# Causal attention, then two layers of local attention with gated feed-forward

A Trainium2 kernel in raw Bass, and a series of changes to it. Each change is traced through the code, then its result is given.

`causal_attention` writes its states to DRAM, and `local_layers` runs two layers over them, each with an attention loop over tiles and a feed-forward loop. In the attention loop the tensor engine handles tile `t` while it projects queries, keys and values of tile `f + 1` and stacks its queries and keys. PSUM holds `F`, `S`, `T` and `O`; ScalarE copies the transposes and the values out as a float32r high part, and VectorE subtracts that from the same PSUM bank to get the low part. Nothing is scheduled automatically: each engine runs its own program, and counting semaphores, with waits written mostly as functions of `t` and `f`, together with the order of each engine's queue, order producers and consumers. Between the loops all five engines pass a drain and a common count in `meet`.

## The inputs

The reference program's inputs, by name, type and shape:

~~~text
L0_attn_x: float32 [8, 1024, 256]
L0_attn_mask: int32 [2, 512]
L0_attn_Wq: float32 [256, 256]
L0_attn_Wk: float32 [256, 256]
L0_attn_Wv: float32 [256, 256]
L0_attn_gq: float32 [16]
L0_attn_bq: float32 [16]
L0_attn_gk: float32 [16]
L0_attn_bk: float32 [16]
L0_attn_Wo: float32 [256, 256]
L0_attn_bo: float32 [256]
L0_ffn_wqkv: float32 [2, 256, 1536]
L0_ffn_q_scale: float32 [2, 64]
L0_ffn_k_scale: float32 [2, 64]
L0_ffn_wo: float32 [2, 512, 256]
L0_ffn_ln_g: float32 [2, 256]
L0_ffn_ln_b: float32 [2, 256]
L0_ffn_w1: float32 [2, 256, 1364]
L0_ffn_b1: float32 [2, 1364]
L0_ffn_w2: float32 [2, 682, 256]
L0_ffn_b2: float32 [2, 256]
~~~

## The kernel

This version passes the check below. Parts that the changes do not touch are left out, as marked.

~~~python
from contextlib import ExitStack
import concourse.bass as bass
from concourse import mybir
F32 = mybir.dt.float32
F32R = mybir.dt.float32r
BF16 = mybir.dt.bfloat16
ALU = mybir.AluOpType
ACT = mybir.ActivationFunctionType
AX = mybir.AxisListType
P = 128
BANK = 512
EPS = 1e-5
LEAD = P
def wait_alone(eng, sem, value, spare):
    eng.wait_ge(sem, value)
    eng.sem_inc(spare, 1)
def causal_attention(nc, x, w_qkv, w_out, ln_g, ln_b, b_out, ident_in, mask_in, x_mid):
    B, L, E = x.shape
    TILES = L // P
    KC = E // P
    D = 16
    GROUPS = 4
    HG = 4
    GW = 3 * HG * D
    QW = HG * D
    CH = BANK // P
    CHUNKS = TILES // CH
    UNITS = CHUNKS * HG * CH
    BLOCKS = CHUNKS * HG
    TCH = sum(-(-(i + 1) // CH) for i in range(TILES)) * HG
    NT = 3
    assert TCH % NT == 0
    with ExitStack() as ctx:
        def sb(name, shape, dt):
            return ctx.enter_context(nc.sbuf_tensor(name, shape, dt))
        def ps(name, shape, dt=F32):
            return ctx.enter_context(nc.psum_tensor(name, shape, dt))
        def sem(name):
            return ctx.enter_context(nc.semaphore(name))
# ... lines 40 to 62 left out
        NP = 2
# ... lines 64 to 75 left out
        S = [ps(f"a_S{i}", [P, 2 * BANK]) for i in range(2)]
        T = [ps(f"a_T{i}", [P, BANK]) for i in range(NT)]
        O = ps("a_O", [P, BANK])
# ... lines 79 to 127 left out
        def v_at(tile, off):
            return v_st[:, tile, :].rearrange("p (h n) -> p h n", h=HG)[:, :, off:off + D]
# ... lines 130 to 187 left out
        def _(pe):
            pe.wait_ge(w_ready, 2 * KC + 4)
            with pe.Fori(0, B) as b:
# ... lines 191 to 198 left out
                with pe.Fori(0, GROUPS) as g:
# ... lines 200 to 230 left out
                    def scores(q):
                        c, j, ii = unit[q]
                        i, r, p = c * CH + ii, j % 2, j // 2
                        w = (i + 1) * P
                        if q == 0:
                            pe.wait_ge(pt_act, n * 4 + 4)
                            pe.wait_ge(pt_dve, n * 4 + 4)
                            pe.wait_ge(v_hi_done, n * 4 + 4)
                            pe.wait_ge(v_lo_done, n * 4 + 4)
                        if q >= 2:
                            pe.wait_ge(exp_done, n * UNITS + q)
                        out = S[q % 2]
                        for k0 in range(0, w, BANK):
                            k1 = min(w, k0 + BANK)
                            pe.matmul(out[:, k0:k1], qT[64 * r:64 * r + 64, p, i * P:(i + 1) * P],
                                      kT[64 * r:64 * r + 64, p, k0:k1], start=True, stop=(k1 < w))
                        pe.matmul(out[:, i * P:w], ident_b[:, :], mask_b[:, :], start=False, stop=True,
                                  ).then_inc(s_done, 1)
                    def turn(q):
                        pe.wait_ge(prob_ok, n * UNITS + q + 1)
                        for z in range(first_tch[q], first_tch[q + 1]):
                            _, k0, k1 = tch[z]
                            if z >= NT:
                                pe.wait_ge(tlo_done, n * TCH + z - NT + 2)
                            for kt in range(k0, k1):
                                t = pe.transpose(T[z % NT][:, (kt - k0) * P:(kt - k0 + 1) * P],
                                                 prob[:, q % NP, kt * P:(kt + 1) * P], ident[:, :])
                            t.then_inc(t_done, 1)
                    def mix(v):
                        c, j = v // HG, v % HG
                        pe.wait_ge(tlo_done, n * TCH + first_tch[CH * v + CH] + 1)
                        if j == 0 and c:
                            pe.wait_ge(olo_done, n * CHUNKS + c + 1)
                        for kt in range((c + 1) * CH):
                            off = max(0, kt - c * CH) * P
                            for a in (pT_hi[:, v % 2], pT_lo):
                                mm = pe.matmul(O[:, off:BANK], v_st[:, kt, j * P:(j + 1) * P], a[:, kt, off:BANK],
                                               start=(j == 0 and kt == 0 and a is not pT_lo),
                                               stop=(j == HG - 1 and kt == (c + 1) * CH - 1 and a is pT_lo))
                        mm.then_inc(pv_done, 1)
                    for q in range(UNITS + 3):
                        if q < UNITS:
# ... lines 273 to 287 left out
        def _(act):
            act.nop().then_inc(exp_done, 1)
            with act.Fori(0, B) as b:
                for m in range(TILES // 2):
                    act.wait_ge(xT_done, b * (TILES // 2) + m + 1)
                    act.activation(xT_hi[:, :, 2 * m * P:(2 * m + 2) * P],
                                   pX[m].rearrange("p (k n) -> p k n", k=KC), ACT.Copy).then_inc(xT_hi_done, 1)
                with act.Fori(0, GROUPS) as g:
                    n = b * GROUPS + g
                    for m in range(TILES // 2):
                        act.wait_ge(qkv_done, n * 4 + m + 1)
                        src = pX[m][:, 0:2 * GW].rearrange("p (i s h d) -> p i s h d", i=2, s=3, h=HG)
                        for s in range(2):
                            act.activation(qk[:, s, 2 * m * HG:(2 * m + 2) * HG, :].rearrange(
                                "p (i h) d -> p i (h d)", i=2), src[:, :, s].rearrange("p i h d -> p i (h d)"),
                                ACT.Copy).then_inc(qk_ready, 1)
                        for i in range(2):
                            t = act.activation(v_at(2 * m + i, 0), src[:, i, 2], ACT.Copy)
# ... lines 306 to 311 left out
                    act.activation(parts[:, 0, :, 0:2, :], qkc[:, 0].unsqueeze(2).broadcast_to([P, TILES * HG, 2, D]),
                                   ACT.Copy).then_inc(part_hi, 1)
                    act.activation(parts[:, 1, :, 0:4:2, :], qkc[:, 1].unsqueeze(2).broadcast_to([P, TILES * HG, 2, D]),
                                   ACT.Copy).then_inc(part_hi, 1)
                    for z in range(0, 8, 2):
                        s, p, c = z // 4, z // 2 % 2, z % 2
                        act.wait_ge(pt_done, n * 8 + z + 1)
                        act.activation((qT, kT)[s][:, p, c * BANK:(c + 1) * BANK], pR[z % 4][:, :],
                                       ACT.Copy).then_inc(pt_act, 1)
                    def expo(q):
                        c, j, ii = unit[q]
                        w = (c * CH + ii + 1) * P
                        act.wait_ge(max_done, n * UNITS + q + 1)
                        if q >= NP:
                            act.wait_ge(t_done, n * TCH + first_tch[q - NP + 1])
                        act.activation(prob[:, q % NP, 0:w], S[q % 2][:, 0:w], ACT.Exp, bias=stats[:, 0, q:q + 1],
                                       accum_out=stats[:, 1, q:q + 1]).then_inc(exp_done, 1)
                    def turned(q):
                        c, j, ii = unit[q]
                        v = q // CH
                        if v >= 2 and ii == 0:
                            act.wait_ge(pv_done, n * BLOCKS + v - 1)
                        for z in range(first_tch[q], first_tch[q + 1]):
                            _, k0, k1 = tch[z]
                            act.wait_ge(t_done, n * TCH + z + 1)
                            act.activation(pT_hi[:, v % 2, k0:k1, ii * P:(ii + 1) * P],
                                           T[z % NT][:, 0:(k1 - k0) * P].rearrange("p (k n) -> p k n", n=P),
                                           ACT.Copy).then_inc(thi_done, 1)
                    def taken(c):
                        act.wait_ge(pv_done, n * BLOCKS + (c + 1) * HG)
                        act.activation(oT_hi[:, bass.ds(g, 1), c * BANK:(c + 1) * BANK], O[:, :],
                                       ACT.Copy).then_inc(ohi_done, 1)
                    for q in range(UNITS + 4):
                        if q < UNITS:
# ... lines 346 to 353 left out
        def _(dve):
            count = [0]
            def chain(ins, base):
                count[0] += 1
                ins.then_inc(link, 1)
                dve.wait_ge(link, base + count[0])
# ... lines 360 to 370 left out
            dve.tensor_tensor(wo_lo[:, :, :], stage[:, 0:GROUPS, :], wo_hi[:, :, :].bitcast(F32),
                              ALU.subtract).then_inc(w_ready, 1)
            dve.tensor_copy(ident_b[:, :], ident[:, :]).then_inc(w_ready, 1)
            dve.wait_ge(d_const[1], 16)
            dve.tensor_copy(mask_b[:, :], mask_f[:, :]).then_inc(w_ready, 1)
# ... lines 376 to 381 left out
            LINKS = 4
            with dve.Fori(0, B) as b:
                for m in range(TILES // 2):
                    dve.wait_ge(xT_hi_done, b * (TILES // 2) + m + 1)
                    dst = slice(2 * m * P, (2 * m + 2) * P)
                    dve.tensor_tensor(xT_lo[:, :, dst], pX[m].rearrange("p (k n) -> p k n", k=KC),
                                      xT_hi[:, :, dst].bitcast(F32), ALU.subtract).then_inc(xT_lo_done, 1)
                with dve.Fori(0, GROUPS) as g:
# ... lines 390 to 402 left out
                    M = 2 * TILES * HG
# ... lines 404 to 435 left out
                    def maximum(q):
                        c, j, ii = unit[q]
                        w = (c * CH + ii + 1) * P
                        dve.wait_ge(s_done, n * UNITS + q + 1)
                        dve.tensor_reduce(stats[:, 0, q:q + 1], S[q % 2][:, 0:w], AX.X, ALU.max,
                                          negate=True).then_inc(max_done, 1)
                    def total(q):
                        dve.wait_ge(exp_done, n * UNITS + q + 2)
                        dve.reciprocal(stats[:, 2, q:q + 1], stats[:, 1, q:q + 1]).then_inc(rec_done, 1)
                    def turned(q):
                        c, j, ii = unit[q]
                        v = q // CH
                        if ii == 0 and v >= 1:
                            dve.wait_ge(pv_done, n * BLOCKS + v)
                        for z in range(first_tch[q], first_tch[q + 1]):
                            _, k0, k1 = tch[z]
                            dve.wait_ge(thi_done, n * TCH + z + 1)
                            dve.tensor_tensor(pT_lo[:, k0:k1, ii * P:(ii + 1) * P],
                                              T[z % NT][:, 0:(k1 - k0) * P].rearrange("p (k n) -> p k n", n=P),
                                              pT_hi[:, v % 2, k0:k1, ii * P:(ii + 1) * P].bitcast(F32),
                                              ALU.subtract).then_inc(tlo_done, 1)
                    def taken(c):
                        dve.wait_ge(ohi_done, n * CHUNKS + c + 1)
                        dve.tensor_tensor(oT_lo[:, bass.ds(g, 1), c * BANK:(c + 1) * BANK], O[:, :],
                                          oT_hi[:, bass.ds(g, 1), c * BANK:(c + 1) * BANK].bitcast(F32),
                                          ALU.subtract).then_inc(olo_done, 1)
# ... lines 462 to 490 left out
def local_layers(nc, xs, B, out, rot, rot_scale, w_qkv, w_out, ident_in, mask_in, ln_gb, w1, b1, w2, b2):
    LAYERS = 2
    L, E = out.shape[1], out.shape[2]
    H, D = 8, 64
    W = H * D
    KC = E // P
    OC = W // P
    TILES = L // P
    U = 4
    TURNS = TILES // U
    assert TURNS == 2
    TL = B * TILES
    NQ = B * TURNS
    HH = H // 2
    HID = w1.shape[3] // 2
    FT = -(-HID // P)
    FR = [min(P, HID - f * P) for f in range(FT)]
    GT = 4
    NG = L // P // GT
    with ExitStack() as ctx:
        def keep(name, shape, dt):
            return ctx.enter_context(nc.sbuf_tensor(name, shape, dt))
        def ps(name, shape, dt=F32):
            return ctx.enter_context(nc.psum_tensor(name, shape, dt))
        def sem(name):
            return ctx.enter_context(nc.semaphore(name))
        ident = keep("l_ident", [P, P], F32)
        ident_b = keep("l_ident_b", [P, P], BF16)
        mask_f = keep("l_mask_f", [P, 3, 2, P], F32)
# ... lines 520 to 540 left out
        F = [ps(f"l_F{i}", [P, BANK]) for i in range(3)]
        S = ps("l_S", [P, HH, 2 * P])
        T = ps("l_T", [P, 2, BANK])
        O = ps("l_O", [P, BANK])
# ... lines 545 to 552 left out
        def sb(name, shape, dt):
            return place.enter_context(nc.sbuf_tensor(name, shape, dt))
# ... lines 555 to 565 left out
        mx = sb("l_mx", [P, 4, H], F32)
        prob = sb("l_prob", [P, H, 2, P], F32)
        pT_hi = sb("l_pT_hi", [P, 2, HH, 2, P], F32R)
        pT_lo = sb("l_pT_lo", [P, 2, HH, 2, P], F32R)
        oT_hi = sb("l_oT_hi", [P, OC, P], F32R)
        oT_lo = sb("l_oT_lo", [P, OC, P], F32R)
# ... lines 572 to 598 left out
        mx_ok = sem("l_mx_ok")
        exp_ok = sem("l_exp_ok")
        ri_ok = sem("l_ri_ok")
        pT_done = sem("l_pT_done")
        pT_hi_ok = sem("l_pT_hi_ok")
        pT_lo_ok = sem("l_pT_lo_ok")
        pv_done = sem("l_pv_done")
        osb_ok = sem("l_osb_ok")
        oT_done = sem("l_oT_done")
# ... lines 608 to 612 left out
        FZ = (F[0], F[1], F[2], F[1])
        FP = (F[1], F[2], F[0])
# ... lines 615 to 629 left out
        A = [F[0], T[:, 0, :]]
        G = [F[1], T[:, 1, :]]
        ZT = [S[:, :, :].rearrange("p h n -> p (h n)")[:, 0:BANK], S[:, :, :].rearrange("p h n -> p (h n)")[:, BANK:]]
        Y = [F[2], O]
# ... lines 634 to 653 left out
        ENGINES = 5
        def meet(eng, k):
            eng.drain().then_inc(phase, 1)
            wait_alone(eng, phase, ENGINES * k, spare)
        def next_tile(q, u):
            return bass.ds(q * U + u + 1, 1) if u < U - 1 else bass.ds(U - q * U, 1)
        block = ctx.enter_context(nc.Block())
        @block.sync
        def _(sp):
            for n, (dst, src) in enumerate([(ident[:, :], ident_in), (mask_f[:, :, :, :], mask_in),
                                            (rot_sb[:, :, :, :], rot)]):
                sp.dma_start(dst, src).then_inc(d_c[n], 16)
            with sp.Fori(0, LAYERS) as l:
                SPLITS = 2 * (2 * KC + KC + 2)
# ... lines 668 to 678 left out
                def load(r, v):
                    sp.dma_start(xt[:, v, :], xs[l, bass.ds(r + 1, P), :]).then_inc(d_x[v], 16)
                    sp.dma_start(h2[:, v, :], xs[l, bass.ds(r, P), P:E]).then_inc(d_h[v], 16)
                def store(r, c, v):
                    sp.wait_ge(y_ok, c + 2)
                    sp.dma_start(xs[2, bass.ds(r + 1, P), :], yb[:, v, :]).then_inc(d_y[v], 16)
                load(LEAD, 0)
                with sp.Fori(0, B) as b:
                    with sp.Fori(0, TURNS) as q:
                        m = (l * B + b) * TURNS + q
                        row = LEAD + b * (L + 1) + q * (U * P)
                        for u in range(U):
                            load(row + ((u + 1) * P if u < U - 1 else U * P + q), (u + 1) % U)
                            store(row + (u - 1) * P if u else row + q - (P + 1), U * m + l + u, u % 2)
                store(LEAD + B * (L + 1) - 1 - P, (l + 1) * TL + l, 0)
                wait_alone(sp, d_y[0], (l + 1) * (TL // 2 + 1) * 16 + 1, spare)
                wait_alone(sp, d_y[1], (l + 1) * (TL // 2) * 16 + 1, spare)
                meet(sp, 2 * l + 1)
                with sp.Fori(0, B) as b:
# ... lines 698 to 722 left out
        def _(pool):
# ... lines 724 to 731 left out
            with pool.Fori(0, LAYERS) as l:
                def front(f, tile, v):
                    wait_alone(pool, kc_ok, f + 1, spare)
                    k3 = kc[:, :].rearrange("p (h d) -> p h d", h=H)
                    def row(z, a, c):
                        return tab[:, tile, z, a:c].broadcast_to([P, H, c - a])
# ... lines 738 to 751 left out
                    pool.tensor_tensor(rn[:, v, 0:H], ss[:, 1, 0:H], half[:, 0:H], ALU.pow).then_inc(rn_ok[0], 1)
                front(l * (TL + 1), slice(0, 1), 0)
                with pool.Fori(0, B) as b:
                    with pool.Fori(0, TURNS) as q:
# ... lines 756 to 780 left out
        def _(pe):
            pe.wait_ge(const_ok, 6 + 2)
            with pe.Fori(0, LAYERS) as l:
                wait_alone(pe, split, (l + 1) * 2 * (3 * KC + 2), spare)
                def turn_x(f, v, loads):
                    pe.wait_ge(d_x[v], 16 * loads)
                    pe.wait_ge(d_h[v], 16 * loads)
                    pe.transpose(T[:, 1, 0:P], xt[:, v, 0:P], ident[:, :])
                    pe.transpose(T[:, 1, P:2 * P], h2[:, v, :], ident[:, :]).then_inc(hT_done, 1)
                def project(f, s):
                    if s == 1:
                        pe.wait_ge(hT_lo_ok, f + 1)
                    elif s == 0:
                        pe.wait_ge(st_lo_ok, 4 * f + 1)
                    else:
                        pe.wait_ge(st_lo_ok, 4 * f + 2)
                    ops = [(a, w, k) for k in range(KC) for a, w in ((hT_hi, wq_hi), (hT_lo, wq_hi), (hT_hi, wq_lo))]
                    for z, (a, w, k) in enumerate(ops):
                        mm = pe.matmul(FP[s][:, :], a[:, k, :], w[:, k, s * W:(s + 1) * W],
                                       start=(z == 0), stop=(z == len(ops) - 1))
                    mm.then_inc(proj_done[s], 1)
                def stack(f, z):
                    s, hf = z // 2, z % 2
                    if z == 0:
                        pe.wait_ge(qr_ok, f + 1)
                        pe.wait_ge(vlo_ok, f + 1)
                    elif z == 1:
                        pe.wait_ge(sq_ok[0], f + 1)
                    elif z == 2:
                        pe.wait_ge(kr_ok, f + 1)
                        pe.wait_ge(sq_ok[1], f + 1)
                    else:
                        pe.wait_ge(st_lo_ok, 4 * f + 3)
                    for h in range(HH):
                        tr = pe.transpose(FZ[z][:, h * P:(h + 1) * P],
                                          qd[:, s, hf * HH + h, :, :].rearrange("p a d -> p (a d)"), ident[:, :])
                    tr.then_inc(qkT_done, 1)
                def scores(t, f, hf, mk):
                    pe.wait_ge(st_lo_ok, 4 * f + 4 + hf)
                    if hf:
                        pe.wait_ge(exp_ok, 4 * t + 2)
                    for h in range(HH):
                        hh = hf * HH + h
                        for z, kk in enumerate((k_hi, k_lo)):
                            pe.matmul(S[:, h, :], q_st[:, hh, :], kk[:, hh].rearrange("p a n -> p (a n)"),
                                      start=(z == 0), stop=False)
                        mm = pe.matmul(S[:, h, :], ident_b[:, :], mk.rearrange("p o a n -> p (o a n)"),
                                       start=False, stop=True)
                    mm.then_inc(s_done, 1)
                def turn_p(t, hf, c):
                    pe.wait_ge(exp_ok, 4 * t + 2 * hf + c + 1)
                    for z in range(4):
                        h, s = 2 * c + z // 2, z % 2
                        tr = pe.transpose(T[:, c, z * P:(z + 1) * P], prob[:, hf * HH + h, s, :], ident[:, :])
                    tr.then_inc(pT_done, 1)
                def mix(t, f, hf):
                    if hf == 0:
                        pe.wait_ge(y_ok, f + 2)
                        pe.wait_ge(vlo_ok, f + 2)
                    for h in range(HH):
                        if h % 2 == 0:
                            pe.wait_ge(pT_lo_ok, 4 * t + 2 * hf + h // 2 + 1)
                        hh = hf * HH + h
                        ops = [(a, v, s) for s in range(2) for a, v in ((pT_hi, v_hi), (pT_hi, v_lo), (pT_lo, v_hi))]
                        for z, (a, v, s) in enumerate(ops):
                            mm = pe.matmul(O[:, hh * D:(hh + 1) * D], a[:, hf, h, s, :], v[:, s, hh, :],
                                           start=(z == 0), stop=(z == len(ops) - 1))
                    mm.then_inc(pv_done, 1)
                def turn_o(t):
                    pe.wait_ge(osb_ok, t + 1)
                    for k in range(OC):
                        tr = pe.transpose(T[:, 0, k * P:(k + 1) * P],
                                          osb[:, 2 * k:2 * k + 2, :].rearrange("p a d -> p (a d)"), ident[:, :])
                    tr.then_inc(oT_done, 1)
                def project_out(c):
                    pe.wait_ge(oT_lo_ok, c + 1)
                    ops = [(a, w, k) for k in range(OC) for a, w in ((oT_hi, wo_hi), (oT_lo, wo_hi), (oT_hi, wo_lo))]
                    for z, (a, w, k) in enumerate(ops):
                        mm = pe.matmul(O[:, 0:E], a[:, k, :], w[:, k, :], start=(z == 0), stop=(z == len(ops) - 1))
                    mm.then_inc(wo_done, 1)
                f = l * (TL + 1)
                turn_x(f, 0, l * (NQ + 1) + 1)
                for s in (1, 0):
                    project(f, s)
                for z in range(4):
                    stack(f, z)
                project(f, 2)
                with pe.Fori(0, B) as b:
                    with pe.Fori(0, TURNS) as q:
                        m = (l * B + b) * TURNS + q
                        for u in range(U):
                            t, f = U * m + u, U * m + l + u
                            turn_x(f + 1, (u + 1) % U, m + 1 if u < U - 1 else m + l + 2)
                            scores(t, f, 0, mask_b[:, bass.ds(q, 1)] if u == 0 else
                                   mask_b[:, 1:2] if u % 2 == 0 else mask_b[:, 2:3])
                            turn_o(t)
                            project(f + 1, 1)
                            project(f + 1, 0)
                            project_out(f)
                            turn_p(t, 0, 0)
                            turn_p(t, 0, 1)
                            scores(t, f, 1, mask_b[:, bass.ds(q, 1)] if u == 0 else
                                   mask_b[:, 1:2] if u % 2 == 0 else mask_b[:, 2:3])
                            stack(f + 1, 0)
                            stack(f + 1, 1)
                            mix(t, f, 0)
                            turn_p(t, 1, 0)
                            project(f + 1, 2)
                            turn_p(t, 1, 1)
                            stack(f + 1, 2)
                            stack(f + 1, 3)
                            mix(t, f, 1)
                turn_o((l + 1) * TL)
                project_out((l + 1) * TL + l)
                meet(pe, 2 * l + 1)
                with pe.Fori(0, B) as b:
                    with pe.Fori(0, NG) as g:
                        m = (l * B + b) * NG + g
                        pe.wait_ge(z_ok, m + 1)
                        for k in range(KC):
                            for t in range(GT):
                                tr = pe.transpose(ZT[k][:, t * P:(t + 1) * P], mz[:, t, k * P:(k + 1) * P], ident[:, :])
                            tr.then_inc(zT_done, 1)
                        pe.wait_ge(zlo_ok, m + 1)
                        for f in range(FT):
# ... lines 906 to 927 left out
        def _(act):
            with act.Fori(0, LAYERS) as l:
                def x_hi(f):
                    act.wait_ge(hT_done, f + 1)
                    act.activation(hT_hi[:, :, :].rearrange("p k n -> p (k n)"), T[:, 1, 0:2 * P],
                                   ACT.Copy).then_inc(hT_hi_ok, 1)
                def o_hi(c):
                    act.wait_ge(oT_done, c + 1)
                    act.activation(oT_hi[:, :, :].rearrange("p k n -> p (k n)"), T[:, 0, :],
                                   ACT.Copy).then_inc(oT_hi_ok, 1)
                def copy_k(f):
                    act.wait_ge(proj_done[1], f + 1)
                    act.activation(kc[:, :], FP[1][:, :], ACT.Copy).then_inc(kc_ok, 1)
                def second(f, s):
                    act.wait_ge((q_first, k_first)[s], f + 1)
                    act.activation(qd[:, s, :, 1, :], qd[:, s, :, 0, :], ACT.Copy).then_inc((qr_ok, kr_ok)[s], 1)
                def square(f, s):
                    if s:
                        act.wait_ge(proj_done[1], f + 1)
                    else:
                        act.wait_ge(q_terms, f + 1)
                    act.activation(sq[:, s * H:(s + 1) * H, :].rearrange("p h d -> p (h d)"), FP[s][:, :],
                                   ACT.Square).then_inc(sq_ok[s], 1)
                def expo(t, hf, v):
                    act.wait_ge(mx_ok, 2 * t + hf + 1)
                    for hh in range(hf * HH, (hf + 1) * HH):
                        e = act.activation(prob[:, hh].rearrange("p a n -> p (a n)"), S[:, hh % HH, :], ACT.Exp,
                                           bias=mx[:, 1, hh:hh + 1], scale=rn[:, v, hh:hh + 1],
                                           accum_out=mx[:, 2, hh:hh + 1])
                        if hh % 2:
                            e.then_inc(exp_ok, 1)
                def p_hi(t, hf, c):
                    act.wait_ge(pT_done, 4 * t + 2 * hf + c + 1)
                    act.activation(pT_hi[:, hf, 2 * c:2 * c + 2].rearrange("p h s n -> p (h s n)"),
                                   T[:, c, :], ACT.Copy).then_inc(pT_hi_ok, 1)
                def stack_hi(f, z, v):
                    s, hf = z // 2, z % 2
                    act.wait_ge(qkT_done, 4 * f + z + 1)
                    hs = slice(hf * HH, (hf + 1) * HH)
                    act.activation(q_st[:, hs, :] if s == 0 else k_hi[:, hs, v, :],
                                   FZ[z][:, :].rearrange("p (h n) -> p h n", h=HH), ACT.Copy).then_inc(st_hi_ok, 1)
                def values_hi(f, v):
                    act.wait_ge(proj_done[2], f + 1)
                    act.activation(v_hi[:, v].rearrange("p h d -> p (h d)"), F[0][:, :], ACT.Copy).then_inc(vhi_ok, 1)
                f = l * (TL + 1)
                x_hi(f)
                copy_k(f)
                for s in (1, 0):
                    square(f, s)
                for z in range(4):
                    if z % 2 == 0:
                        second(f, z // 2)
                    stack_hi(f, z, 0)
                with act.Fori(0, B) as b:
                    with act.Fori(0, TURNS) as q:
                        m = (l * B + b) * TURNS + q
                        for u in range(U):
                            t, f, v = U * m + u, U * m + l + u, (u + 1) % 2
                            x_hi(f + 1)
                            values_hi(f, u % 2)
                            o_hi(f)
                            copy_k(f + 1)
                            expo(t, 0, u % 2)
                            square(f + 1, 1)
                            square(f + 1, 0)
                            second(f + 1, 0)
                            p_hi(t, 0, 0)
                            p_hi(t, 0, 1)
                            stack_hi(f + 1, 0, v)
                            stack_hi(f + 1, 1, v)
                            expo(t, 1, u % 2)
                            p_hi(t, 1, 0)
                            second(f + 1, 1)
                            p_hi(t, 1, 1)
                            stack_hi(f + 1, 2, v)
                            stack_hi(f + 1, 3, v)
                o_hi((l + 1) * TL + l)
                values_hi((l + 1) * TL + l, 0)
                meet(act, 2 * l + 1)
                with act.Fori(0, B) as b:
                    with act.Fori(0, NG) as g:
                        m = (l * B + b) * NG + g
                        act.wait_ge(zT_ok, m * 2 + 2)
                        act.activation(zT_hi[:, :, :], zT[:, :, :], ACT.Copy).then_inc(zhi_ok, 1)
                        for f in range(FT):
                            r = FR[f]
                            act.wait_ge(ag_done, m * FT + f + 1)
                            act.activation(gel[0:r, f % 2, :], G[f % 2][0:r, :], ACT.Gelu,
                                           bias=b1_col[0:r, 1, f:f + 1]).then_inc(gel_ok, 1)
                            act.wait_ge(hid_ok, m * FT + f + 1)
                            act.activation(hid_hi[0:r, f, :], hid[0:r, f % 2, :], ACT.Copy).then_inc(hhi_ok, 1)
                        act.wait_ge(w2_done, (m + 1) * GT)
                meet(act, 2 * l + 2)
        @block.vector
        def _(dve):
            dve.wait_ge(d_c[0], 16)
            dve.tensor_copy(ident_b[:, :], ident[:, :]).then_inc(const_ok, 1)
            dve.wait_ge(d_c[1], 16)
            dve.tensor_copy(mask_b[:, :, :, :], mask_f[:, :, :, :]).then_inc(const_ok, 1)
# ... lines 1027 to 1030 left out
            with dve.Fori(0, LAYERS) as l:
                SPLITS = 2 * (3 * KC + 2)
# ... lines 1033 to 1038 left out
                HW = 3 * W // 2
# ... lines 1040 to 1051 left out
                def x_lo(f):
                    dve.wait_ge(hT_hi_ok, f + 1)
                    dve.tensor_tensor(hT_lo[:, :, :].rearrange("p k n -> p (k n)"), T[:, 1, 0:2 * P],
                                      hT_hi[:, :, :].rearrange("p k n -> p (k n)").bitcast(F32),
                                      ALU.subtract).then_inc(hT_lo_ok, 1)
                def o_lo(c):
                    dve.wait_ge(oT_hi_ok, c + 1)
                    dve.tensor_tensor(oT_lo[:, :, :].rearrange("p k n -> p (k n)"), T[:, 0, :],
                                      oT_hi[:, :, :].rearrange("p k n -> p (k n)").bitcast(F32),
                                      ALU.subtract).then_inc(oT_lo_ok, 1)
                def residual(c, v, w, stores):
                    dve.wait_ge(wo_done, c + 1)
                    dve.wait_ge(d_y[w], 16 * stores + 1)
                    dve.tensor_tensor(yb[:, w, :], O[:, 0:E], xt[:, v, :], ALU.add).then_inc(y_ok, 1)
                def norms(f, s):
                    hs = slice(s * H, (s + 1) * H)
                    dve.wait_ge(sq_ok[s], f + 1)
                    dve.tensor_reduce(ss[:, 0, hs], sq[:, hs, :], AX.X, ALU.add).then_inc(sum_ok[s], 1)
                    dve.wait_ge(sum_ok[s], f + 1)
                    dve.tensor_scalar(ss[:, 1, hs], ss[:, 0, hs], 1e-24, None, ALU.max).then_inc(ss_ok[s], 1)
                def rotate_q(f, tile):
                    wait_alone(dve, proj_done[0], f + 1, spare)
                    q3 = F[1][:, :].rearrange("p (h d) -> p h d", h=H)
                    def row(z, a, c):
                        return tab[:, tile, z, a:c].broadcast_to([P, H, c - a])
                    dve.tensor_tensor(ta[:, 0], q3, row(0, 0, D), ALU.mult)
                    dve.tensor_tensor(tb[:, 0, :, 0:D // 2], q3[:, :, D // 2:D], row(1, 0, D // 2), ALU.mult)
                    dve.tensor_tensor(tb[:, 0, :, D // 2:D], q3[:, :, 0:D // 2], row(1, D // 2, D),
                                      ALU.mult).then_inc(q_terms, 1)
                    dve.wait_ge(q_terms, f + 1)
                    dve.tensor_tensor(qd[:, 0, :, 0, :], ta[:, 0], tb[:, 0], ALU.add).then_inc(q_first, 1)
                def stack_lo(f, z, v):
                    s, hf = z // 2, z % 2
                    dve.wait_ge(st_hi_ok, 4 * f + z + 1)
                    src = FZ[z][:, :].rearrange("p (h n) -> p h n", h=HH)
                    hs = slice(hf * HH, (hf + 1) * HH)
                    if s == 0:
                        dve.tensor_tensor(q_st[D:P, hs, :], src[D:P], q_st[D:P, hs, :].bitcast(F32),
                                          ALU.subtract).then_inc(st_lo_ok, 1)
                    else:
                        dve.tensor_tensor(k_lo[:, hs, v, :], src, k_hi[:, hs, v, :].bitcast(F32),
                                          ALU.subtract).then_inc(st_lo_ok, 1)
                def values_lo(f, v):
                    dve.wait_ge(vhi_ok, f + 1)
                    dve.tensor_tensor(v_lo[:, v].rearrange("p h d -> p (h d)"), F[0][:, :],
                                      v_hi[:, v].rearrange("p h d -> p (h d)").bitcast(F32),
                                      ALU.subtract).then_inc(vlo_ok, 1)
                def maximum(t, f, hf, v):
                    hs = slice(hf * HH, (hf + 1) * HH)
                    dve.wait_ge(s_done, 2 * t + hf + 1)
                    dve.tensor_reduce(mx[:, 0, hs], S[:, :, :], AX.X, ALU.max, negate=True).then_inc(m_ok, 1)
                    dve.wait_ge(rn_ok[0], f + 1)
                    dve.wait_ge(m_ok, 2 * t + hf + 1)
                    dve.tensor_tensor(mx[:, 1, hs], mx[:, 0, hs], rn[:, v, hs], ALU.mult).then_inc(mx_ok, 1)
                def p_lo(t, hf):
                    for c in range(2):
                        dve.wait_ge(pT_hi_ok, 4 * t + 2 * hf + c + 1)
                        dve.tensor_tensor(pT_lo[:, hf, 2 * c:2 * c + 2].rearrange("p h s n -> p (h s n)"), T[:, c, :],
                                          pT_hi[:, hf, 2 * c:2 * c + 2].rearrange("p h s n -> p (h s n)").bitcast(F32),
                                          ALU.subtract).then_inc(pT_lo_ok, 1)
                def normalise(t):
                    dve.wait_ge(exp_ok, 4 * t + 4)
                    dve.reciprocal(mx[:, 3, :], mx[:, 2, :]).then_inc(ri_ok, 1)
                    dve.wait_ge(ri_ok, t + 1)
                    dve.wait_ge(pv_done, 2 * t + 2)
                    dve.tensor_tensor(osb[:, :, :], O[:, :].rearrange("p (h d) -> p h d", h=H),
                                      mx[:, 3, :].unsqueeze(2).broadcast_to([P, H, D]), ALU.mult).then_inc(osb_ok, 1)
                f = l * (TL + 1)
                x_lo(f)
                rotate_q(f, slice(0, 1))
                for s in (1, 0):
                    norms(f, s)
                stack_lo(f, 0, 0)
                stack_lo(f, 1, 0)
                stack_lo(f, 2, 0)
                stack_lo(f, 3, 0)
                with dve.Fori(0, B) as b:
                    with dve.Fori(0, TURNS) as q:
                        m = (l * B + b) * TURNS + q
                        for u in range(U):
                            t, f, v = U * m + u, U * m + l + u, (u + 1) % 2
                            x_lo(f + 1)
                            values_lo(f, u % 2)
                            maximum(t, f, 0, u % 2)
                            o_lo(f)
                            rotate_q(f + 1, next_tile(q, u))
                            residual(f, (u - 1) % U, u % 2, 2 * m + (u // 2) + (l if u % 2 == 0 else 0))
                            norms(f + 1, 1)
                            p_lo(t, 0)
                            maximum(t, f, 1, u % 2)
                            stack_lo(f + 1, 0, v)
                            stack_lo(f + 1, 1, v)
                            norms(f + 1, 0)
                            p_lo(t, 1)
                            stack_lo(f + 1, 2, v)
                            stack_lo(f + 1, 3, v)
                            normalise(t)
                values_lo((l + 1) * TL + l, 0)
                o_lo((l + 1) * TL + l)
                residual((l + 1) * TL + l, U - 1, 0, (l + 1) * TL // 2 + l)
                meet(dve, 2 * l + 1)
                with dve.Fori(0, B) as b:
                    with dve.Fori(0, NG) as g:
                        m = (l * B + b) * NG + g
                        dve.wait_ge(d_mx, 16 * (m + 1))
                        dve.wait_ge(d_mh, 16 * (m + 1))
                        for t in range(GT):
                            dve.bn_stats(mbn[:, t, 0, :], mxt[:, t, 0:P])
                            st = dve.bn_stats(mbn[:, t, 1, :], mh2[:, t, :])
                        st.then_inc(bn_ok, 1)
# ... lines 1162 to 1215 left out
def build(nc, h, out):
    B, L, E = h["x"].shape
    xs = nc.dram_tensor("states", (3, LEAD + B * (L + 1) + P + 1, E), F32, kind="Internal").ap()
    causal_attention(nc, h["x"], h["w_qkv"], h["w_out"], h["ln_g"], h["ln_b"], h["b_out"], h["ident"], h["mask"], xs)
    local_layers(nc, xs, B, out, h["rot"], h["rot_scale"], h["lw_qkv"], h["lw_out"], h["ident"], h["lmask"],
                 h["ln_gb"], h["w1"], h["b1"], h["w2"], h["b2"])
def layout(v):
# ... lines 1223 to 1233 left out
    out["b_out"] = np.ascontiguousarray(np.broadcast_to(v["L0_attn_bo"][None], (p, 256)))
    out["ident"] = np.eye(p, dtype=np.float32)
    i = np.arange(p)
    out["mask"] = np.where(i[:, None] >= i[None, :], 0.0, -1e30).astype(np.float32)
# ... lines 1238 to 1279 left out
def kernel(**inputs):
# ... lines 1281 to 1286 left out
    h = {k: nc.dram_tensor(k, t.shape, F32, kind="ExternalInput").ap() for k, t in a.items()}
    B, L, E = a["x"].shape
    out = nc.dram_tensor("out", (B, L, E), F32, kind="ExternalOutput").ap()
# ... lines 1290 to 1293 left out
~~~

## The check

Each version is built for the chip and then run in the instruction-level simulator with its race detector on. The run must end, and the outputs must be finite and agree with the reference within bounds. A version can fail by a data race (a PSUM bank conflict among them), a semaphore race, a deadlock, NaN or inf, wrong values, a read of memory that it has not written, or a refusal by the build. The simulator fills memory that was never written with NaN and refuses most reads of bytes that still belong to an earlier tile.

## Change 1, to the kernel above

~~~diff
--- before.py
+++ after.py
@@ -827,19 +827,19 @@
                         mm = pe.matmul(S[:, h, :], ident_b[:, :], mk.rearrange("p o a n -> p (o a n)"),
                                        start=False, stop=True)
                     mm.then_inc(s_done, 1)
-                def turn_p(t, hf, c):
-                    pe.wait_ge(exp_ok, 4 * t + 2 * hf + c + 1)
-                    for z in range(4):
-                        h, s = 2 * c + z // 2, z % 2
-                        tr = pe.transpose(T[:, c, z * P:(z + 1) * P], prob[:, hf * HH + h, s, :], ident[:, :])
-                    tr.then_inc(pT_done, 1)
+                def turn_p(t, hf):
+                    pe.wait_ge(exp_ok, 2 * t + hf + 1)
+                    for c in range(2):
+                        for z in range(4):
+                            h, s = 2 * c + z // 2, z % 2
+                            tr = pe.transpose(T[:, c, z * P:(z + 1) * P], prob[:, hf * HH + h, s, :], ident[:, :])
+                        tr.then_inc(pT_done, 1)
                 def mix(t, f, hf):
                     if hf == 0:
                         pe.wait_ge(y_ok, f + 2)
                         pe.wait_ge(vlo_ok, f + 2)
+                    pe.wait_ge(pT_lo_ok, 4 * t + 2 * hf + 2)
                     for h in range(HH):
-                        if h % 2 == 0:
-                            pe.wait_ge(pT_lo_ok, 4 * t + 2 * hf + h // 2 + 1)
                         hh = hf * HH + h
                         ops = [(a, v, s) for s in range(2) for a, v in ((pT_hi, v_hi), (pT_hi, v_lo), (pT_lo, v_hi))]
                         for z, (a, v, s) in enumerate(ops):
@@ -877,16 +877,14 @@
                             project(f + 1, 1)
                             project(f + 1, 0)
                             project_out(f)
-                            turn_p(t, 0, 0)
-                            turn_p(t, 0, 1)
+                            turn_p(t, 0)
                             scores(t, f, 1, mask_b[:, bass.ds(q, 1)] if u == 0 else
                                    mask_b[:, 1:2] if u % 2 == 0 else mask_b[:, 2:3])
                             stack(f + 1, 0)
                             stack(f + 1, 1)
                             mix(t, f, 0)
-                            turn_p(t, 1, 0)
                             project(f + 1, 2)
-                            turn_p(t, 1, 1)
+                            turn_p(t, 1)
                             stack(f + 1, 2)
                             stack(f + 1, 3)
                             mix(t, f, 1)
@@ -954,12 +952,12 @@
                         e = act.activation(prob[:, hh].rearrange("p a n -> p (a n)"), S[:, hh % HH, :], ACT.Exp,
                                            bias=mx[:, 1, hh:hh + 1], scale=rn[:, v, hh:hh + 1],
                                            accum_out=mx[:, 2, hh:hh + 1])
-                        if hh % 2:
-                            e.then_inc(exp_ok, 1)
-                def p_hi(t, hf, c):
-                    act.wait_ge(pT_done, 4 * t + 2 * hf + c + 1)
-                    act.activation(pT_hi[:, hf, 2 * c:2 * c + 2].rearrange("p h s n -> p (h s n)"),
-                                   T[:, c, :], ACT.Copy).then_inc(pT_hi_ok, 1)
+                    e.then_inc(exp_ok, 1)
+                def p_hi(t, hf):
+                    for c in range(2):
+                        act.wait_ge(pT_done, 4 * t + 2 * hf + c + 1)
+                        act.activation(pT_hi[:, hf, 2 * c:2 * c + 2].rearrange("p h s n -> p (h s n)"),
+                                       T[:, c, :], ACT.Copy).then_inc(pT_hi_ok, 1)
                 def stack_hi(f, z, v):
                     s, hf = z // 2, z % 2
                     act.wait_ge(qkT_done, 4 * f + z + 1)
@@ -991,14 +989,12 @@
                             square(f + 1, 1)
                             square(f + 1, 0)
                             second(f + 1, 0)
-                            p_hi(t, 0, 0)
-                            p_hi(t, 0, 1)
+                            p_hi(t, 0)
                             stack_hi(f + 1, 0, v)
                             stack_hi(f + 1, 1, v)
                             expo(t, 1, u % 2)
-                            p_hi(t, 1, 0)
                             second(f + 1, 1)
-                            p_hi(t, 1, 1)
+                            p_hi(t, 1)
                             stack_hi(f + 1, 2, v)
                             stack_hi(f + 1, 3, v)
                 o_hi((l + 1) * TL + l)
@@ -1110,7 +1106,7 @@
                                           pT_hi[:, hf, 2 * c:2 * c + 2].rearrange("p h s n -> p (h s n)").bitcast(F32),
                                           ALU.subtract).then_inc(pT_lo_ok, 1)
                 def normalise(t):
-                    dve.wait_ge(exp_ok, 4 * t + 4)
+                    dve.wait_ge(exp_ok, 2 * t + 2)
                     dve.reciprocal(mx[:, 3, :], mx[:, 2, :]).then_inc(ri_ok, 1)
                     dve.wait_ge(ri_ok, t + 1)
                     dve.wait_ge(pv_done, 2 * t + 2)
~~~

The change makes `expo` increment `exp_ok` once per call, merges the paired `turn_p` and `p_hi` calls into one per half, and has `mix` wait once on `pT_lo_ok`. Two things are to be checked: whether `turn_p(t, 1)` overwrites `T` only after `p_lo(t, 0)` has read it, and whether the `exp_ok` count awaited by `scores` for `hf` = 1 is reached by `expo(t, 0)`.

`mix(t, f, 0)` now has `pe.wait_ge(pT_lo_ok, 4 * t + 2 * hf + 2)` ahead of its head loop. `p_lo` adds one count after reading each half of `T`, and each read waits on `pT_hi_ok`, which `p_hi` adds after its own read. A count of 4t + 2 therefore means both halves have been read by both engines. `turn_p(t, 1)` stands behind that wait on the tensor queue, so the first place holds.

`expo` ends in `e.then_inc(exp_ok, 1)`: one count per call, two per tile. `scores` still has `pe.wait_ge(exp_ok, 4 * t + 2)`. In the first tile, `expo(0, 0)` brings the count to 1 and `scores(0, 0, 1)` asks for 2.

The second count belongs to `expo(0, 1)`, which on ScalarE stands behind `stack_hi(1, 0)`. That call needs `qkT_done` at 5. The prologue gave 4, and the fifth comes from `stack(1, 0)`, which is behind the waiting `scores(0, 0, 1)`. `expo(0, 1)` also needs `maximum(0, 0, 1)`, which needs those same scores. The kernel deadlocks.

Verdict: it deadlocks.

Result: the version deadlocked.

~~~text
DeadlockException: Deadlock detected!
simulate(): machine quiescent with 32 timeline(s) still parked — deadlock:
  core 0 I-2793: parked on SemWait { wait: SyncWait { sync_type: semaphore, id: 196, ant_name: Some("l_q_ss_ok"), wait_mode: sem_ge_reg, wait_value: None, wait_reg: Some("Pool_tmp_2754") }, receive_overhead_ns: 35 }
  core 0 I-2795: parked on DeviceAcquire { device: Engine { engine: Pool, component: WAIT_STAGE }, role: OTHER, parts: DeviceParts { mask: 65535, mode: 0 } }
  core 0 I-3208: parked on DeviceAcquire { device: Engine { engine: PE, component: WAIT_STAGE }, role: OTHER, parts: DeviceParts { mask: 65535, mode: 0 } }
  core 0 I-3208: parked on SemWait { wait: SyncWait { sync_type: semaphore, id: 215, ant_name: Some("l_exp_ok"), wait_mode: sem_ge_reg, wait_value: None, wait_reg: Some("PE_tmp_3205") }, receive_overhead_ns: 29 }
[cut]
~~~

## Change 2, to the kernel above

~~~diff
--- before.py
+++ after.py
@@ -818,7 +818,7 @@
                 def scores(t, f, hf, mk):
                     pe.wait_ge(st_lo_ok, 4 * f + 4 + hf)
                     if hf:
-                        pe.wait_ge(exp_ok, 4 * t + 2)
+                        pe.wait_ge(exp_ok, 2 * t + 1)
                     for h in range(HH):
                         hh = hf * HH + h
                         for z, kk in enumerate((k_hi, k_lo)):
@@ -837,9 +837,8 @@
                     if hf == 0:
                         pe.wait_ge(y_ok, f + 2)
                         pe.wait_ge(vlo_ok, f + 2)
+                    pe.wait_ge(pT_lo_ok, 4 * t + 2 * hf + 2)
                     for h in range(HH):
-                        if h % 2 == 0:
-                            pe.wait_ge(pT_lo_ok, 4 * t + 2 * hf + h // 2 + 1)
                         hh = hf * HH + h
                         ops = [(a, v, s) for s in range(2) for a, v in ((pT_hi, v_hi), (pT_hi, v_lo), (pT_lo, v_hi))]
                         for z, (a, v, s) in enumerate(ops):
@@ -1110,7 +1109,7 @@
                                           pT_hi[:, hf, 2 * c:2 * c + 2].rearrange("p h s n -> p (h s n)").bitcast(F32),
                                           ALU.subtract).then_inc(pT_lo_ok, 1)
                 def normalise(t):
-                    dve.wait_ge(exp_ok, 4 * t + 4)
+                    dve.wait_ge(exp_ok, 2 * t + 2)
                     dve.reciprocal(mx[:, 3, :], mx[:, 2, :]).then_inc(ri_ok, 1)
                     dve.wait_ge(ri_ok, t + 1)
                     dve.wait_ge(pv_done, 2 * t + 2)
~~~

The change sets the `exp_ok` waits in `scores` and `normalise` to two counts per tile and gives `mix` one `pT_lo_ok` wait before its head loop. Two things are to be checked: whether the wait in `scores` for `hf` = 1 covers every read of `S` by `expo(t, 0)`, and whether the wait in `normalise` covers every sum written to `mx[:, 2, :]`.

`scores` for `hf` = 1 now waits for `exp_ok` at 2t + 1, while `expo` still adds a count after each odd head, four per tile. For t = 0 a count of 1 covers heads 0 and 1 only. Ahead of it on the tensor queue stands `turn_p(t, 0, 1)`, whose wait is 4t + 2, the count that head 3 adds. The Trainium skill, page "PSUM — Partial Sum Buffer", gives ScalarE a strict FIFO queue and says matmuls start in program order, so all four heads of `S` are read before the new scores are written.

`normalise` waits for 2t + 2, which for t = 0 `expo(0, 0)` alone supplies. Ahead of it on VectorE stands `p_lo(t, 1)`. Its second subtraction needs `pT_hi_ok` at 4t + 4 from `p_hi(t, 1, 1)`, which needs `pT_done` at 4t + 4 from `turn_p(t, 1, 1)`, which waited for `exp_ok` at 4t + 4. That count follows head 7, so all eight sums are written before the reciprocal.

Verdict: it passes the check.

Result: the version passed the check.

## Change 3, on top of change 2

~~~diff
--- before.py
+++ after.py
@@ -827,12 +827,13 @@
                         mm = pe.matmul(S[:, h, :], ident_b[:, :], mk.rearrange("p o a n -> p (o a n)"),
                                        start=False, stop=True)
                     mm.then_inc(s_done, 1)
-                def turn_p(t, hf, c):
-                    pe.wait_ge(exp_ok, 4 * t + 2 * hf + c + 1)
-                    for z in range(4):
-                        h, s = 2 * c + z // 2, z % 2
-                        tr = pe.transpose(T[:, c, z * P:(z + 1) * P], prob[:, hf * HH + h, s, :], ident[:, :])
-                    tr.then_inc(pT_done, 1)
+                def turn_p(t, hf):
+                    pe.wait_ge(exp_ok, 2 * t + hf + 1)
+                    for c in range(2):
+                        for z in range(4):
+                            h, s = 2 * c + z // 2, z % 2
+                            tr = pe.transpose(T[:, c, z * P:(z + 1) * P], prob[:, hf * HH + h, s, :], ident[:, :])
+                        tr.then_inc(pT_done, 1)
                 def mix(t, f, hf):
                     if hf == 0:
                         pe.wait_ge(y_ok, f + 2)
@@ -876,16 +877,14 @@
                             project(f + 1, 1)
                             project(f + 1, 0)
                             project_out(f)
-                            turn_p(t, 0, 0)
-                            turn_p(t, 0, 1)
+                            turn_p(t, 0)
                             scores(t, f, 1, mask_b[:, bass.ds(q, 1)] if u == 0 else
                                    mask_b[:, 1:2] if u % 2 == 0 else mask_b[:, 2:3])
                             stack(f + 1, 0)
                             stack(f + 1, 1)
                             mix(t, f, 0)
-                            turn_p(t, 1, 0)
                             project(f + 1, 2)
-                            turn_p(t, 1, 1)
+                            turn_p(t, 1)
                             stack(f + 1, 2)
                             stack(f + 1, 3)
                             mix(t, f, 1)
@@ -953,12 +952,12 @@
                         e = act.activation(prob[:, hh].rearrange("p a n -> p (a n)"), S[:, hh % HH, :], ACT.Exp,
                                            bias=mx[:, 1, hh:hh + 1], scale=rn[:, v, hh:hh + 1],
                                            accum_out=mx[:, 2, hh:hh + 1])
-                        if hh % 2:
-                            e.then_inc(exp_ok, 1)
-                def p_hi(t, hf, c):
-                    act.wait_ge(pT_done, 4 * t + 2 * hf + c + 1)
-                    act.activation(pT_hi[:, hf, 2 * c:2 * c + 2].rearrange("p h s n -> p (h s n)"),
-                                   T[:, c, :], ACT.Copy).then_inc(pT_hi_ok, 1)
+                    e.then_inc(exp_ok, 1)
+                def p_hi(t, hf):
+                    for c in range(2):
+                        act.wait_ge(pT_done, 4 * t + 2 * hf + c + 1)
+                        act.activation(pT_hi[:, hf, 2 * c:2 * c + 2].rearrange("p h s n -> p (h s n)"),
+                                       T[:, c, :], ACT.Copy).then_inc(pT_hi_ok, 1)
                 def stack_hi(f, z, v):
                     s, hf = z // 2, z % 2
                     act.wait_ge(qkT_done, 4 * f + z + 1)
@@ -990,14 +989,12 @@
                             square(f + 1, 1)
                             square(f + 1, 0)
                             second(f + 1, 0)
-                            p_hi(t, 0, 0)
-                            p_hi(t, 0, 1)
+                            p_hi(t, 0)
                             stack_hi(f + 1, 0, v)
                             stack_hi(f + 1, 1, v)
                             expo(t, 1, u % 2)
-                            p_hi(t, 1, 0)
                             second(f + 1, 1)
-                            p_hi(t, 1, 1)
+                            p_hi(t, 1)
                             stack_hi(f + 1, 2, v)
                             stack_hi(f + 1, 3, v)
                 o_hi((l + 1) * TL + l)
~~~

The change makes `expo` increment `exp_ok` once per call and merges the paired `turn_p` and `p_hi` calls into one call per half. Two things are to be checked: whether every wait on `exp_ok` counts one increment per `expo` call, and whether both halves of `T` have been read by `p_hi` and `p_lo` before a later transpose writes them.

`expo(t, 0)` brings `exp_ok` to 2t + 1 and `expo(t, 1)` to 2t + 2. The printed waits are `2 * t + 1` in `scores`, `2 * t + hf + 1` in `turn_p` and `2 * t + 2` in `normalise`, all on that scale. The count sits on the last of four heads; the Trainium skill, page "PSUM — Partial Sum Buffer", calls the ScalarE queue strict FIFO, so it covers the other three. `turn_p(t, 1)` can be served, since `scores(t, f, 1)`, `stack(f + 1, 0)` and `stack(f + 1, 1)`, which `expo(t, 1)` depends on, are ahead of it.

`turn_p(t, 0)` writes both halves of `T` behind `project(f + 1, 1)`, which waits for `x_lo`, and `project_out(f)`, which waits for `o_lo`. The next writer, `turn_p(t, 1)`, stands behind the wait in `mix(t, f, 0)` for `pT_lo_ok` at 4t + 2. `turn_x` and `turn_o` of the next tile stand behind 4t + 4 in `mix(t, f, 1)`. `p_lo` adds one count per half read and itself waits on `p_hi`, so both reads are over each time.

Verdict: it passes the check.

Result: the version passed the check.

## Change 4, on top of change 3

~~~diff
--- before.py
+++ after.py
@@ -871,9 +871,9 @@
                         for u in range(U):
                             t, f = U * m + u, U * m + l + u
                             turn_x(f + 1, (u + 1) % U, m + 1 if u < U - 1 else m + l + 2)
+                            turn_o(t)
                             scores(t, f, 0, mask_b[:, bass.ds(q, 1)] if u == 0 else
                                    mask_b[:, 1:2] if u % 2 == 0 else mask_b[:, 2:3])
-                            turn_o(t)
                             project(f + 1, 1)
                             project(f + 1, 0)
                             project_out(f)
@@ -883,10 +883,10 @@
                             stack(f + 1, 0)
                             stack(f + 1, 1)
                             mix(t, f, 0)
-                            project(f + 1, 2)
                             turn_p(t, 1)
                             stack(f + 1, 2)
                             stack(f + 1, 3)
+                            project(f + 1, 2)
                             mix(t, f, 1)
                 turn_o((l + 1) * TL)
                 project_out((l + 1) * TL + l)
@@ -976,13 +976,13 @@
                     if z % 2 == 0:
                         second(f, z // 2)
                     stack_hi(f, z, 0)
+                values_hi(f, 0)
                 with act.Fori(0, B) as b:
                     with act.Fori(0, TURNS) as q:
                         m = (l * B + b) * TURNS + q
                         for u in range(U):
                             t, f, v = U * m + u, U * m + l + u, (u + 1) % 2
                             x_hi(f + 1)
-                            values_hi(f, u % 2)
                             o_hi(f)
                             copy_k(f + 1)
                             expo(t, 0, u % 2)
@@ -997,8 +997,9 @@
                             p_hi(t, 1)
                             stack_hi(f + 1, 2, v)
                             stack_hi(f + 1, 3, v)
+                            act.wait_ge(pv_done, 2 * t + 2)
+                            values_hi(f + 1, v)
                 o_hi((l + 1) * TL + l)
-                values_hi((l + 1) * TL + l, 0)
                 meet(act, 2 * l + 1)
                 with act.Fori(0, B) as b:
                     with act.Fori(0, NG) as g:
@@ -1121,15 +1122,15 @@
                 stack_lo(f, 1, 0)
                 stack_lo(f, 2, 0)
                 stack_lo(f, 3, 0)
+                values_lo(f, 0)
                 with dve.Fori(0, B) as b:
                     with dve.Fori(0, TURNS) as q:
                         m = (l * B + b) * TURNS + q
                         for u in range(U):
                             t, f, v = U * m + u, U * m + l + u, (u + 1) % 2
                             x_lo(f + 1)
-                            values_lo(f, u % 2)
+                            o_lo(f)
                             maximum(t, f, 0, u % 2)
-                            o_lo(f)
                             rotate_q(f + 1, next_tile(q, u))
                             residual(f, (u - 1) % U, u % 2, 2 * m + (u // 2) + (l if u % 2 == 0 else 0))
                             norms(f + 1, 1)
@@ -1142,7 +1143,7 @@
                             stack_lo(f + 1, 2, v)
                             stack_lo(f + 1, 3, v)
                             normalise(t)
-                values_lo((l + 1) * TL + l, 0)
+                            values_lo(f + 1, v)
                 o_lo((l + 1) * TL + l)
                 residual((l + 1) * TL + l, U - 1, 0, (l + 1) * TL // 2 + l)
                 meet(dve, 2 * l + 1)
~~~

The change moves `values_hi` and `values_lo` to the end of the preceding tile, `project(f + 1, 2)` behind the stacks, and `turn_o` and `o_lo` ahead of `scores` and `maximum`. Two things are to be checked: whether `v_hi` and `v_lo` slots are rewritten only after `mix(t, f, 1)` has read them, and whether the `vlo_ok` counts awaited by `stack` and `mix` still match `values_lo`.

`mix` reads both slots of `v_hi` and `v_lo`. `values_hi(f + 1, v)` writes slot `(u + 1) % 2`, last read by `mix(t, f, 1)`. Directly ahead of it stands `act.wait_ge(pv_done, 2 * t + 2)`; `mix` adds one count per call, so that number includes `mix(t, f, 1)`, which needs no value of `f + 1`. `values_lo(f + 1, v)` waits on `vhi_ok` at f + 2, so `v_lo` follows as well.

`stack(f + 1, 0)` and `mix(t, f, 0)` wait for `vlo_ok` at f + 2, which `values_lo(f)` supplied from the head of the same tile. There is still one call per `f`, TL + 1 per layer, in the same order. `values_lo(f)` now closes the preceding tile or the prologue, and the `proj_done[2]` and `pv_done` counts that ScalarE awaits for `values_hi(f)` come from work issued before this tile. `stack(f + 1, 0)` thus still overwrites `F[0]` after that read.

`o_lo(f)` needs `turn_o(t)`, now equally ahead of `scores(t, f, 0)`. `project(f + 1, 2)` keeps its `st_lo_ok` wait.

Verdict: it passes the check.

Result: the version passed the check.

## Change 5, on top of change 3

~~~diff
--- before.py
+++ after.py
@@ -871,9 +871,9 @@
                         for u in range(U):
                             t, f = U * m + u, U * m + l + u
                             turn_x(f + 1, (u + 1) % U, m + 1 if u < U - 1 else m + l + 2)
+                            turn_o(t)
                             scores(t, f, 0, mask_b[:, bass.ds(q, 1)] if u == 0 else
                                    mask_b[:, 1:2] if u % 2 == 0 else mask_b[:, 2:3])
-                            turn_o(t)
                             project(f + 1, 1)
                             project(f + 1, 0)
                             project_out(f)
@@ -883,10 +883,10 @@
                             stack(f + 1, 0)
                             stack(f + 1, 1)
                             mix(t, f, 0)
-                            project(f + 1, 2)
                             turn_p(t, 1)
                             stack(f + 1, 2)
                             stack(f + 1, 3)
+                            project(f + 1, 2)
                             mix(t, f, 1)
                 turn_o((l + 1) * TL)
                 project_out((l + 1) * TL + l)
@@ -976,13 +976,13 @@
                     if z % 2 == 0:
                         second(f, z // 2)
                     stack_hi(f, z, 0)
+                values_hi(f, 0)
                 with act.Fori(0, B) as b:
                     with act.Fori(0, TURNS) as q:
                         m = (l * B + b) * TURNS + q
                         for u in range(U):
                             t, f, v = U * m + u, U * m + l + u, (u + 1) % 2
                             x_hi(f + 1)
-                            values_hi(f, u % 2)
                             o_hi(f)
                             copy_k(f + 1)
                             expo(t, 0, u % 2)
@@ -997,8 +997,9 @@
                             p_hi(t, 1)
                             stack_hi(f + 1, 2, v)
                             stack_hi(f + 1, 3, v)
+                            act.wait_ge(pv_done, 2 * t + 2)
+                            values_hi(f + 1, v)
                 o_hi((l + 1) * TL + l)
-                values_hi((l + 1) * TL + l, 0)
                 meet(act, 2 * l + 1)
                 with act.Fori(0, B) as b:
                     with act.Fori(0, NG) as g:
@@ -1114,22 +1115,22 @@
                                       mx[:, 3, :].unsqueeze(2).broadcast_to([P, H, D]), ALU.mult).then_inc(osb_ok, 1)
                 f = l * (TL + 1)
                 x_lo(f)
-                rotate_q(f, slice(0, 1))
                 for s in (1, 0):
                     norms(f, s)
+                rotate_q(f, slice(0, 1))
                 stack_lo(f, 0, 0)
                 stack_lo(f, 1, 0)
                 stack_lo(f, 2, 0)
                 stack_lo(f, 3, 0)
+                values_lo(f, 0)
                 with dve.Fori(0, B) as b:
                     with dve.Fori(0, TURNS) as q:
                         m = (l * B + b) * TURNS + q
                         for u in range(U):
                             t, f, v = U * m + u, U * m + l + u, (u + 1) % 2
                             x_lo(f + 1)
-                            values_lo(f, u % 2)
+                            o_lo(f)
                             maximum(t, f, 0, u % 2)
-                            o_lo(f)
                             rotate_q(f + 1, next_tile(q, u))
                             residual(f, (u - 1) % U, u % 2, 2 * m + (u // 2) + (l if u % 2 == 0 else 0))
                             norms(f + 1, 1)
@@ -1142,7 +1143,7 @@
                             stack_lo(f + 1, 2, v)
                             stack_lo(f + 1, 3, v)
                             normalise(t)
-                values_lo((l + 1) * TL + l, 0)
+                            values_lo(f + 1, v)
                 o_lo((l + 1) * TL + l)
                 residual((l + 1) * TL + l, U - 1, 0, (l + 1) * TL // 2 + l)
                 meet(dve, 2 * l + 1)
~~~

The change moves `values_hi` and `values_lo` to the preceding tile's end, reorders `project(f + 1, 2)`, `turn_o` and `o_lo`, and puts the prologue's `rotate_q` after `norms`. Two things are to be checked: whether `v_hi` and `v_lo` slots are rewritten only after `mix` has read them, and whether the prologue's `sq_ok[0]` wait can be met before `rotate_q` increments `q_terms`.

`values_hi(f + 1, v)` stands behind `act.wait_ge(pv_done, 2 * t + 2)`. `mix` adds one `pv_done` per call, two per tile, so the count includes `mix(t, f, 1)`, the last reader of slot `v`. `values_lo(f + 1, v)` waits on `vhi_ok` at f + 2, which that `values_hi` adds. Both slots are rewritten only after their reads, so the first place holds.

In the vector prologue the order is now `x_lo(f)`, `norms(f, 1)`, `norms(f, 0)`, `rotate_q(f, slice(0, 1))`. With f = 0, `norms(0, 1)` needs `square(0, 1)`, which waits only on the key projection, and it proceeds. `norms(0, 0)` waits for `sq_ok[0]` at 1, and the count stands at 0.

That count is added by `square(0, 0)` on ScalarE, whose branch for `s` = 0 is `act.wait_ge(q_terms, f + 1)`: it asks for 1 and finds 0. `q_terms` is added by the third multiplication in `rotate_q(0, ...)`, which stands behind `norms(0, 0)` on VectorE. VectorE waits for ScalarE and ScalarE for VectorE before the first tile starts, and the kernel deadlocks.

Verdict: it deadlocks.

Result: the version deadlocked.

~~~text
DeadlockException: Deadlock detected!
simulate(): machine quiescent with 10 timeline(s) still parked — deadlock:
  Core 0: DVE waits for ACT, ACT waits for DVE.
  The program has branches, so an instruction said to be still to come may never run.
  Core 0: DVE is stuck at I-4725 (TensorReduce, kernel.py:1066): l_q_sq_ok (Sem192) is 0 and must be >= 1. ACT I-4158 (Activation, kernel.py:947) would add 1, but ACT is stuck at it; 4 more instructions would add to it.
  Core 0: ACT is stuck at I-4158 (Activation, kernel.py:947): l_q_terms (Sem202) is 0 and must be >= 1. DVE I-4732 (TensorTensor, kernel.py:1076) would add 1, but comes 5 instructions after I-4725, where DVE is stuck; 4 more instructions would add to it.
[cut]
~~~

## Change 6, on top of change 3

~~~diff
--- before.py
+++ after.py
@@ -838,8 +838,9 @@
                     if hf == 0:
                         pe.wait_ge(y_ok, f + 2)
                         pe.wait_ge(vlo_ok, f + 2)
-                    pe.wait_ge(pT_lo_ok, 4 * t + 2 * hf + 2)
                     for h in range(HH):
+                        if h % 2 == 0:
+                            pe.wait_ge(pT_lo_ok, 4 * t + 2 * hf + h // 2 + 1)
                         hh = hf * HH + h
                         ops = [(a, v, s) for s in range(2) for a, v in ((pT_hi, v_hi), (pT_hi, v_lo), (pT_lo, v_hi))]
                         for z, (a, v, s) in enumerate(ops):
~~~

The change replaces the single `pT_lo_ok` wait at the head of `mix` with one wait before each pair of heads. Two things are to be checked: whether each `pT_lo_ok` count covers the `pT_hi` and `pT_lo` heads that the following matmuls read, and whether later writes to `T` on the tensor queue still follow both reads by `p_lo`.

`p_lo(t, hf)` runs c = 0 and c = 1. Step c writes heads 2c and 2c + 1 of `pT_lo` and adds one count, so `pT_lo_ok` goes from 4t + 2hf to 4t + 2hf + 2. In `mix` the wait before h = 0 asks for 4t + 2hf + 1, which covers heads 0 and 1; the wait before h = 2 asks for 4t + 2hf + 2, which covers heads 2 and 3. Each step of `p_lo` first waits on `pT_hi_ok`, added by the `p_hi` step for the same heads, so `pT_hi` is covered too.

After `turn_p(t, 0)` the next writer of `T` is `turn_p(t, 1)`. It stands behind all of `mix(t, f, 0)`, including the wait for 4t + 2. After `turn_p(t, 1)` come `turn_x` and `turn_o` of the next tile, behind 4t + 4 in `mix(t, f, 1)`. The Trainium skill, page "TensorE: Matmul & The Clock Gate", says matmuls start in program order, and a transpose is one of them. Both halves are therefore read before either is rewritten.

Verdict: it passes the check.

Result: the version passed the check.
